# A change to a kernel

A Trainium2 kernel in raw Bass. Each change is traced through the code before it is run; then its result is given, and at the end why.

## The inputs

From the reference program:

~~~python
kernel_name = 'mk_hybrid_d1_jaxref_r4_f2c84c'
~~~

The reference program's inputs, by name, type and shape:

~~~text
L0_attn_a_X: float32 [4, 2048, 256]
L0_attn_a_q_proj: float32 [256, 256]
L0_attn_a_k_proj: float32 [256, 256]
L0_attn_a_v_proj: float32 [256, 256]
L0_attn_a_o_proj: float32 [256, 256]
L0_attn_b_W_k: float32 [256, 256]
L0_attn_b_W_v: float32 [256, 256]
L0_attn_b_W_c: float32 [256, 256]
L0_attn_b_leaky_key_beta: float32 [1, 16, 1, 1]
L0_attn_b_key_scale: float32 [1, 16, 1, 1]
L0_attn_b_v_coef: float32 [1, 16, 1, 1]
L0_attn_b_val_scale: float32 [1, 16, 1, 1]
L0_ffn_W_r: float32 [256, 256]
L0_ffn_W_k: float32 [256, 256]
L0_ffn_W_v: float32 [256, 256]
L0_ffn_mu_r: float32 [256]
L0_ffn_mu_k: float32 [256]
~~~

## The kernel

This version passes the check below. Parts that the changes do not touch are left out, as marked.

~~~python
from contextlib import ExitStack
import concourse.bass as bass
from concourse import mybir
F32 = mybir.dt.float32
BF16 = mybir.dt.bfloat16
I32 = mybir.dt.int32
ACT = mybir.ActivationFunctionType
ALU = mybir.AluOpType
AX_X = mybir.AxisListType.X
P = 128
B, S, D, H = 4, 2048, 256, 16
DK = D // H
KT = D // P
NT = S // P
CH = 512
NCH = S // CH
TB = CH // P
HG = 4
NHG = H // HG
HS = 32
EPS = 1e-5
# ... lines 22 to 34 left out
RSQRT_MAGIC = 0x5F3759DF
WQ, WK, WV, WO, FR, FK, FV, BK, BV, BC = range(10)
# ... lines 37 to 50 left out
GB = 3
# ... lines 52 to 54 left out
NP_BUF = 4
# ... lines 56 to 58 left out
    for i, bk in enumerate(BANKS):
# ... lines 60 to 69 left out
LAST_GROUP = [max(i // GB for st, _, _ in VALUE_SETS for i, u in st if u[0] == qc) for qc in range(NCH)]
TURN_GROUP = [min(g + 3, NG - 1) for g in LAST_GROUP]
LOADS = len(PART_RUNS) + 2
# ... lines 73 to 84 stand in the diff
    with ExitStack() as ctx:
        def sb(name, shape, dt=F32):
            return ctx.enter_context(nc.sbuf_tensor(name, shape, dt))
        def sem(name):
            return ctx.enter_context(nc.semaphore(name))
        part_d = {"A": nc.dram_tensor("part_a", (2, 3 * DK, H, S), BF16, kind="Internal").ap(),
                  "B": nc.dram_tensor("part_b", (1, 3 * DK, H, S), BF16, kind="Internal").ap()}
        rows_d = nc.dram_tensor("max_rows", (2, 3, HG * S), BF16, kind="Internal").ap()
        wT = sb("wT", [P, 10, KT, D])
        x_res = sb("x_res", [P, NT, D])
        xnT = sb("xnT", [P, KT, S + 4])
# ... lines 96 to 101 left out
        ident = sb("ident", [P, P])
# ... lines 103 to 105 left out
        head_sel = sb("head_sel", [P, KT, H], BF16)
# ... lines 107 to 111 left out
        decay = sb("decay", [P, KT])
        v_coef = sb("v_coef", [P, KT])
        mu = sb("mu", [P, 2, KT])
        ln_st = sb("ln_st", [P, TB, 6])
        ln_mv = sb("ln_mv", [P, TB, 2])
        nw_v = sb("nw_v", [P, P])
        nw_y = sb("nw_y", [P, P])
        nw_u = sb("nw_u", [P, P])
# ... lines 120 to 144 left out
        kT = high[:, 0:KT * S].rearrange("p (k n) -> p k n", k=KT)
        vT = high[:, KT * S:2 * KT * S].rearrange("p (k n) -> p k n", k=KT)
        w_nat = high[:, 0:10 * 512].rearrange("p (w m d) -> p w m d", w=10, m=KT)
        xnt_a = [o_tok[:, TB * i:TB * (i + 1), :] for i in range(2)]
        sq_k, sq_v = (o_tok[:, TB * i:TB * (i + 1), :].rearrange("p t d -> p (t d)") for i in range(2))
# ... lines 150 to 160 stand in the diff
        def tok_bank(bk0, tb):
            return ps[:, bk0 + tb // 2, (tb % 2) * D:(tb % 2 + 1) * D]
# ... lines 163 to 173 left out
        s_x = [sem(f"x_loaded{c}") for c in range(NCH)]
        s_dve = sem("vector_step")
        s_ln = {k: sem(f"ln_{k}_ready") for k in ("a", "ffn", "b")}
        s_lnT = {k: sem(f"ln_{k}_transposed") for k in ("a", "ffn", "b")}
        s_lnC = {k: sem(f"ln_{k}_channel_major") for k in ("a", "ffn", "b")}
# ... lines 179 to 185 stand in the diff
        s_nrm = sem("norms_in_psum")
        s_nmax = sem("norm_max")
        s_flc = sem("flag_column")
        s_flr = sem("flag_row")
        s_fl = sem("flags_ready")
# ... lines 191 to 193 left out
        s_res = sem("attention_residual")
# ... lines 195 to 203 left out
        s_x2 = sem("ffn_residual")
        s_kb = sem("b_keys_in_psum")
        s_kraw = sem("b_keys_copied")
        s_vb = sem("b_values_in_psum")
        s_vraw = sem("b_values_copied")
        s_scan = sem("b_keys_decayed")
        s_vd = sem("b_value_difference")
        s_vm = sem("b_values_mixed")
        s_kt = sem("b_keys_token_major")
        s_vt = sem("b_values_token_major")
        s_sqk = sem("b_key_squares")
        s_sqv = sem("b_value_squares")
        s_kn = sem("b_keys_normed")
        s_vall = sem("b_values_normed")
# ... lines 218 to 224 stand in the diff
        att = {}
        for a in "AB":
            att[a] = {n: sem(f"{n}_{a}") for n in (
                "kq0", "kq1", "scores", "probs", "p_free", "vst",
                "o_ev", "o_T", "o_free", "o_step", "mx_scores", "mx_used", "mx_col", "mx_T", "mx_step", "mx_row",
                "mx_dma")}
        def held(eng):
            eng.sem_inc(s_held, 1)
# ... lines 233 to 236 left out
        def _(sp):
# ... lines 238 to 253 left out
            def load_parts(a, u, hg, cols):
                for side, r, part, n in PART_RUNS:
                    src = part_d[a][(1 - side) if a == "A" else 0, part * DK:(part + n) * DK,
                                    bass.ds(hg * HG, HG), cols]
                    dst = stage[r * DK:(r + n) * DK, 2 * u + side, :].rearrange("e (j n) -> e j n", j=HG)[:, :, cols]
                    sp.dma_start(dst, src).then_inc(att[a][f"kq{u}"], 16)
# ... lines 260 to 283 left out
            def attend(a, b):
                with sp.Fori(0, NHG // 2) as g:
                    inst = b * NHG + g * 2
                    maxima_rows(a, 0, g * 2, inst)
                    load_group(a, 1, g * 2 + 1, inst + 1)
                    maxima_rows(a, 1, g * 2 + 1, inst + 1)
                    with sp.If(g < NHG // 2 - 1):
                        load_group(a, 0, at_most(g * 2 + 2, NHG - 1), inst + 2)
            def store_part(a, side, m, i, c, done):
                for r in range(3):
                    sp.dma_start(part_d[a][side, r * DK:(r + 1) * DK, m * (H // KT):(m + 1) * (H // KT),
                                           c * CH:(c + 1) * CH].rearrange("e h n -> h e n"),
                                 parts[i][:, r, :]).then_inc(done, 16)
            def load_x(b, c):
                sp.dma_start(x_res[:, TB * c:TB * (c + 1), :],
                             x_d[bass.ds(b, 1), c].rearrange("o p t d -> (o p) t d")).then_inc(s_x[c], 16)
            x_d = t["X"].rearrange("b (c t p) d -> b c p t d", p=P, t=TB)
            out_d = out.rearrange("b (c t p) d -> b c p t d", p=P, t=TB)
            for c in range(NCH):
                load_x(0, c)
# ... lines 304 to 315 stand in the diff
                sp.wait_ge(s_vraw, (b + 1) * NCH)
                sp.wait_ge(s_x2, b * 2 * NCH + NCH)
                held(sp)
# ... lines 319 to 329 stand in the diff
                for c in range(NCH):
                    sp.wait_ge(s_x2, b * 2 * NCH + NCH + c + 1)
                    sp.dma_start(out_d[bass.ds(b, 1), c].rearrange("o p t d -> (o p) t d"),
                                 x_res[:, TB * c:TB * (c + 1), :]).then_inc(s_out[c], 16)
# ... lines 334 to 336 left out
            for c in range(NCH):
                sp.wait_ge(s_out[c], B * 16)
        @block.gpsimd
        def _(pool):
            steps = [0]
            def step(ins):
                steps[0] += 1
                ins.then_inc(s_pool, 1)
            def settle():
                pool.wait_ge(s_pool, steps[0])
# ... lines 347 to 368 left out
            step(pool.affine_select(out=head_sel[:, :, :], in_=head_sel[:, :, :], compare_op=ALU.is_ge, fill=0.0,
                                    base=0, pattern=[[P, KT], [-DK, H]], channel_multiplier=1))
# ... lines 371 to 373 left out
            step(pool.affine_select(out=head_sel[:, :, :], in_=head_sel[:, :, :], compare_op=ALU.is_ge, fill=0.0,
                                    base=DK - 1, pattern=[[-P, KT], [DK, H]], channel_multiplier=-1))
            step(pool.affine_select(out=sel_ch[:, :], in_=sel_ch[:, :], compare_op=ALU.is_ge, fill=0.0,
                                    base=DK - 1, pattern=[[-1, D]], channel_multiplier=DK))
# ... lines 378 to 388 stand in the diff
                sm = att[a]
                for u in range(2):
                    inst = b * NHG + g * 2 + u
                    pool.wait_ge(sm["p_free"], (inst + 1) * NG)
                    held(pool)
                    pool.tensor_copy(
                        v_st[:, u, :, :, 0:DK],
                        v_all[:, :, bass.ds((g * 2 + u) * HG * DK, HG * DK)]
                        .rearrange("p t (j e) -> p t j e", j=HG)).then_inc(sm["vst"], 1)
            def mix(b, p):
                for c in range(NCH):
                    f = b * 2 * NCH + p * NCH + c
                    pool.wait_ge(s_lnC["ffn"], f + 1)
                    now, before = xnT[:, :, c * CH + 1:c * CH + 1 + CH], xnT[:, :, c * CH:c * CH + CH]
                    if c >= 1:
                        pool.wait_ge(s_xr, f)
                    pool.tensor_tensor(x_diff, now, before, ALU.subtract).then_inc(s_diff, 1)
                    pool.wait_ge(s_relu, f + 1)
                    pool.tensor_tensor(k_act, k_act, k_act, ALU.mult).then_inc(s_kact, 1)
# ... lines 408 to 417 stand in the diff
                    attend("A", b, g)
                mix(b, 0)
                for c in range(NCH):
                    e = b * NCH + c
                    pool.wait_ge(s_vraw, b * NCH + min(c + 2, NCH))
                    held(pool)
                    if c >= 1:
                        pool.wait_ge(s_vm, e)
# ... lines 426 to 441 left out
        def _(act):
            for i in range(10):
                act.wait_ge(s_wt_ps, i + 1)
                nc.scalar.copy(wT[:, i].rearrange("p k n -> p (k n)"), ps[:, i % 8, :]).then_inc(s_wt, 1)
# ... lines 446 to 449 left out
            nc.scalar.activation(head_row[:, 0:2, :], head_row[:, 0:2, :], ACT.Exp,
                                 scale=EXP_SCALING).then_inc(s_hp, 1)
# ... lines 452 to 464 stand in the diff
                        nc.scalar.activation(
# ... lines 466 to 471 stand in the diff
                def o_copy(c):
                    channel_major(oT, 0, s_oTp, f0 + c + 1, s_oTc)
                def b_inputs(c):
                    cols = slice(c * CH, (c + 1) * CH)
# ... lines 476 to 479 left out
                for c in range(NCH):
# ... lines 481 to 485 left out
                    nc.scalar.activation(k_act, ps[:, 0:2, :], ACT.Relu).then_inc(s_relu, 1)
                    act.wait_ge(s_rp, f + 1)
                    if c >= 1:
                        act.wait_ge(s_x2, f)
                    nc.scalar.activation(r_gate.rearrange("p t d -> p (t d)"), bank2(6),
                                         ACT.Sigmoid).then_inc(s_sig, 1)
# ... lines 492 to 500 stand in the diff
                        act.wait_ge(s_nrm, e)
                    for i in range(4):
                        act.wait_ge(s_qk, e * 4 + i + 1)
                        if c >= 1:
# ... lines 505 to 536 stand in the diff
            for a in "AB":
                pe.sem_inc(att[a]["p_free"], P_FREE_0)
            pe.wait_ge(s_const, 1)
            pe.wait_ge(s_w, 160)
            for i in range(10):
                if i >= 8:
                    pe.wait_ge(s_wt, i - 7)
                for kt in range(KT):
                    for m in range(KT):
                        last = pe.transpose(ps[:, i % 8, kt * D + m * P:kt * D + (m + 1) * P],
# ... lines 547 to 556 left out
            def to_channels(bk, src):
                for kt in range(KT):
                    for tb in range(TB):
                        last = pe.transpose(ps[:, bk + kt, tb * P:(tb + 1) * P], src[:, tb, kt * P:(kt + 1) * P],
                                            ident[:, :])
                return last
            def to_tokens(bk, src):
                for tb in range(TB):
                    for kt in range(KT):
                        last = pe.transpose(tok_bank(bk, tb)[:, kt * P:(kt + 1) * P],
                                            src[:, kt, tb * P:(tb + 1) * P], ident[:, :])
                return last
            def project_channels(bk, w, m, src):
                for kt in range(KT):
                    last = pe.matmul(ps[:, bk, :], wT[:, w, kt, m * P:(m + 1) * P], src[:, kt, :],
                                     start=(kt == 0), stop=(kt == KT - 1))
                return last
            def project_tokens(bk, w, src):
                for tb in range(TB):
                    for kt in range(KT):
                        last = pe.matmul(tok_bank(bk, tb), src[:, kt, tb * P:(tb + 1) * P], wT[:, w, kt, :],
                                         start=(kt == 0), stop=(kt == KT - 1))
                return last
            def row_maxima(a, u, j, n):
# ... lines 581 to 590 stand in the diff
                                         start=True, stop=True)
                        if diag:
                            last = pe.matmul(o[:, w - P:w], ident_b[:, :], mask_qk[a][:, :], start=False, stop=True,
                                             skip_group_check=True)
                    last.then_inc(sm["mx_scores"], 1)
                pe.wait_ge(sm["mx_col"], n + 1)
                pe.transpose(ps[0:NT, 6, 0:P], row_max[:, :], ident[:, :]).then_inc(sm["mx_T"], 1)
                pe.wait_ge(sm["mx_dma"], (n + 1) * 48)
            def attend(a, b):
# ... lines 600 to 658 left out
                with pe.Fori(0, NHG // 2) as g:
                    for u in range(2):
# ... lines 661 to 676 left out
                        for gi in range(NG):
                            ahead(gi)
                            products(u, inst, gi)
# ... lines 680 to 685 stand in the diff
                def o_turn(c):
                    pe.wait_ge(att["AB"[p]]["o_free"], ((b + 1) * NHG - 1) * NCH + c + 3)
                    if c >= 2:
                        pe.wait_ge(s_x2, f0 + c - 1)
                    to_channels(0, o_tok[:, TB * c:TB * (c + 1), :]).then_inc(s_oTp, 1)
                def o_project(c):
                    pe.wait_ge(s_oTc, f0 + c + 1)
                    if c >= 1:
                        pe.wait_ge(s_res, f0 + c)
                    project_tokens(2, WO if p == 0 else BC, oT).then_inc(s_oproj, 1)
# ... lines 696 to 732 left out
                for c in range(NCH):
# ... lines 734 to 740 left out
                        b_turn(c - 1)
                    ffn_out(c)
# ... lines 743 to 757 stand in the diff
                    xc = xnT[:, :, c * CH + 1:c * CH + 1 + CH]
                    pe.wait_ge(s_lnC["a"], e + 1)
# ... lines 760 to 766 stand in the diff
                        pe.wait_ge(s_vcopy, e)
                    project_tokens(6, WV, xc).then_inc(s_v, 1)
                    pe.wait_ge(s_h, e * 4 + 4)
                    if c + 1 < NCH:
                        pe.wait_ge(s_lnC["a"], e + 2)
                    else:
# ... lines 773 to 779 stand in the diff
                held(pe)
                pe.matmul(ps[0:1, 0, 0:H], fl_col[:, :], ident[0:H, 0:H], start=True, stop=True).then_inc(s_flr, 1)
                pe.wait_ge(s_fl, b + 1)
# ... lines 783 to 813 stand in the diff
        def _(dve):
            for a in "AB":
                dve.sem_inc(att[a]["o_free"], 2)
# ... lines 817 to 820 left out
            nc.vector.tensor_tensor(head_row[:, 2, :], head_row[:, 0, :], head_row[:, 0, :],
                                    ALU.mult).then_inc(s_hp, 1)
            dve.wait_ge(s_hp, 5)
            nc.vector.tensor_scalar(flags["B"][:, 0:H], head_row[:, 2, :], SAFE, None, ALU.is_gt)
# ... lines 825 to 827 left out
            nc.vector.tensor_scalar(flags["B"][:, H:H + NHG], fl_any[:, :], SAFE, None, ALU.is_gt)
            dve.wait_ge(s_hp_ps, 1)
            for kt in range(KT):
                nc.vector.tensor_copy(decay[:, kt:kt + 1], ps[:, 0, 2 * kt:2 * kt + 1])
                nc.vector.tensor_copy(v_coef[:, kt:kt + 1], ps[:, 0, 2 * kt + 1:2 * kt + 2])
# ... lines 833 to 881 stand in the diff
                    sm = att[a]
# ... lines 883 to 889 stand in the diff
                    nc.vector.tensor_tensor(row_max[:, :], pmax[:, 0, :], pmax[:, 1, :],
                                            ALU.max).then_inc(sm["mx_col"], 1)
                    dve.wait_ge(sm["mx_T"], n + 1)
                    mt = ps[0:NT, 6, 0:P]
                    nc.vector.tensor_scalar(m_part[0][:, :], mt, -1.0, None, ALU.mult).then_inc(sm["mx_step"], 1)
                    dve.wait_ge(sm["mx_step"], n * 3 + 1)
                    nc.vector.scalar_tensor_tensor(m_rest[:, :], mt, -1.0, m_part[0][:, :], ALU.mult,
                                                   ALU.subtract).then_inc(sm["mx_step"], 1)
# ... lines 898 to 902 left out
                def attend(a):
# ... lines 904 to 913 left out
                                    dve.sem_inc(sm["mx_used"], NMP)
# ... lines 915 to 918 left out
                            dve.sem_inc(sm["mx_used"], NMP * HG)
# ... lines 920 to 940 left out
                    with dve.Fori(0, NHG // 2) as g:
                        for u in range(2):
# ... lines 943 to 947 left out
                            else:
# ... lines 949 to 954 stand in the diff
                        return x_res[:, TB * c:TB * (c + 1), :].rearrange("p t d -> p (t d)")
                    def attention_residual(c):
                        dve.wait_ge(s_oproj, f0 + c + 1)
                        nc.vector.tensor_tensor(chunk(c), chunk(c), bank2(2), ALU.add).then_inc(s_res, 1)
                        dve.wait_ge(s_res, f0 + c + 1)
                        layernorm(c, "ffn", f0 + c, xnt[0], min(c, 1))
                    def token_shift(c):
                        f = f0 + c
                        dve.wait_ge(s_diff, f + 1)
                        before = xnT[:, :, c * CH:c * CH + CH]
# ... lines 965 to 974 left out
                    def ffn_residual(c):
# ... lines 976 to 979 left out
                        step(nc.vector.tensor_tensor(gate, gate, bank2(0), ALU.mult))
                        settle()
                        nc.vector.tensor_tensor(chunk(c), chunk(c), gate, ALU.add).then_inc(s_x2, 1)
                        dve.wait_ge(s_x2, f + 1)
# ... lines 984 to 1010 stand in the diff
                step(nc.vector.tensor_reduce(n_top[:, :], n_max[:, :, :], AX_X, ALU.max))
                settle()
                step(nc.vector.tensor_tensor(fl_prod[:, :], n_top[:, 0:1], n_top[:, 1:2], ALU.mult))
                settle()
                nc.vector.tensor_scalar(fl_col[:, :], fl_prod[:, :], 1.1 * SCALE["A"] ** 2, SAFE * SAFE, ALU.mult,
                                        ALU.is_gt).then_inc(s_flc, 1)
                dve.wait_ge(s_flr, b + 1)
                nc.vector.tensor_copy(flags["A"][:, 0:H], ps[0:1, 0, 0:H])
                step(nc.vector.tensor_reduce(fl_any[:, :], ps[0:1, 0, 0:H].rearrange("o (g j) -> o g j", j=HG), AX_X,
                                             ALU.max))
                settle()
                held(dve)
                nc.vector.tensor_copy(flags["A"][:, H:H + NHG], fl_any[:, :]).then_inc(s_fl, 1)
                dve.wait_ge(s_fl, b + 1)
# ... lines 1025 to 1055 stand in the diff
                    for side, (ready, sq) in enumerate(((s_sqk, sq_k), (s_sqv, sq_v))):
                        dve.wait_ge(ready, e + 1)
                        step(nc.vector.tensor_reduce(nw_v[:, side * nh:(side + 1) * nh],
                                                     sq.rearrange("p (g e) -> p g e", e=DK), AX_X, ALU.add))
# ... lines 1060 to 1073 left out
                    settle()
                    if c >= 1:
                        dve.wait_ge(s_knT, 2 * e)
# ... lines 1077 to 1093 stand in the diff
                    if c + 2 < NCH:
                        scan(c + 2)
# ... lines 1096 to 1126 left out
~~~

## The check

Each version is built for the chip and then run in the instruction-level simulator with its race detector on. The run must end, and the outputs must be finite and agree with the reference within bounds. A version can fail by a data race, a semaphore race, a deadlock, NaN or inf, wrong values, a read of memory that it has not written, or a refusal by the build. The simulator fills memory that was never written with NaN and refuses most reads of bytes that still belong to an earlier tile.

## Change 1, to the kernel above

~~~diff
--- before.py
+++ after.py
@@ -73,12 +73,14 @@
 LOADS_0 = NCH * len(PART_RUNS) + 2
 KQ0 = 16 * (LOADS_0 + (NHG // 2 - 1) * LOADS)
 assert NG % 2 == 0 and 2 * NG % NP_BUF == 0
+MAX_GB = 2
+MAX_BUF = 2 * GB // MAX_GB
 MAX_PIECES = []
 for _qb in range(NT):
     _n = _qb // TB + 1
-    MAX_PIECES.append((_qb, 0, min(_n, GB)))
-    if _n > GB:
-        MAX_PIECES.append((_qb, GB, _n - GB))
+    MAX_PIECES.append((_qb, 0, min(_n, MAX_GB)))
+    if _n > MAX_GB:
+        MAX_PIECES.append((_qb, MAX_GB, _n - MAX_GB))
 NMP = len(MAX_PIECES)
 DVE_STEPS = 1024
 def hybrid_kernel(nc, t, out):
@@ -150,11 +152,11 @@
         kn_tok = o_tok[:, 2 * TB:3 * TB, :]
         v_mix = o_tok[:, 3 * TB:4 * TB, :].rearrange("p t d -> p (t d)").rearrange("p (k n) -> p k n", k=KT)
         pf = probs[:, :, :].rearrange("p a n -> p (a n)")
-        parts = [pf[:, i * 768:(i + 1) * 768].bitcast(BF16).rearrange("p (r n) -> p r n", r=3) for i in range(4)]
+        parts = [pf[:, at:at + 768].bitcast(BF16).rearrange("p (r n) -> p r n", r=3) for at in (0, 768, 4608, 5376)]
+        oT = pf[:, 1536:2560].rearrange("p (k n) -> p k n", k=KT)
+        v_diff = oT
         rest = [pf[:, 3072 + i * CH:3072 + (i + 1) * CH] for i in range(2)]
-        oT = pf[:, 4096:5120].rearrange("p (k n) -> p k n", k=KT)
-        v_diff = oT
-        sq_b = [pf[:, 5120 + i * 256:5376 + i * 256].bitcast(BF16) for i in range(4)]
+        sq_b = [pf[:, at:at + 256].bitcast(BF16) for at in (2560, 2816, 4096, 4352)]
         ps = ctx.enter_context(nc.psum_tensor("ps", [P, 8, CH], F32))
         def bank2(i):
             return ps[:, i:i + 2, :].rearrange("p a n -> p (a n)")
@@ -179,7 +181,8 @@
         s_qk = sem("qk_in_psum")
         s_h = sem("qk_high_part")
         s_r1 = sem("qk_rest")
-        s_ml = sem("qk_low_parts")
+        s_mid = sem("qk_mid_part")
+        s_low = sem("qk_low_part")
         s_parts = [sem(f"qk_stored{i}") for i in range(4)]
         s_v = sem("v_in_psum")
         s_vcopy = sem("v_copied")
@@ -218,7 +221,8 @@
         s_knT = sem("b_keys_channel_major")
         s_hB = sem("b_key_high_part")
         s_r1B = sem("b_key_rest")
-        s_mlB = sem("b_key_low_parts")
+        s_midB = sem("b_key_mid_part")
+        s_lowB = sem("b_key_low_part")
         s_partsB = [sem(f"b_key_stored{i}") for i in range(2)]
         s_out = [sem(f"out_stored{c}") for c in range(NCH)]
         s_held = sem("wait_passed")
@@ -304,12 +308,17 @@
             with sp.Fori(0, B) as b:
                 load_rows("A", 0)
                 for c in range(NCH):
-                    for i in range(4):
-                        sp.wait_ge(s_ml, (b * NCH + c) * 8 + 2 * i + 2)
-                        store_part("A", i // 2, i % 2, i, c, s_parts[i])
-                    for i in range(4):
-                        sp.wait_ge(s_parts[i], (b * NCH + c + 1) * 48)
-                    load_parts("A", 0, 0, slice(c * CH, (c + 1) * CH))
+                    for m in range(KT):
+                        for side in range(2):
+                            i = 2 * m + side
+                            sp.wait_ge(s_low, (b * NCH + c) * 4 + i + 1)
+                            store_part("A", side, m, i, c, s_parts[i])
+                        if m == 0:
+                            for side in range(2):
+                                sp.wait_ge(s_parts[side], (b * NCH + c + 1) * 48)
+                            load_parts("A", 0, 0, slice(c * CH, (c + 1) * CH))
+                for i in range(4):
+                    sp.wait_ge(s_parts[i], (b + 1) * NCH * 48)
                 sp.wait_ge(s_fl, b + 1)
                 held(sp)
                 attend("A", b)
@@ -319,11 +328,12 @@
                 load_rows("B", 0)
                 for c in range(NCH):
                     for i in range(2):
-                        sp.wait_ge(s_mlB, (b * NCH + c) * 4 + 2 * i + 2)
+                        sp.wait_ge(s_lowB, (b * NCH + c) * 2 + i + 1)
                         store_part("B", 0, i, 2 * (c % 2) + i, c, s_partsB[i])
-                    for i in range(2):
-                        sp.wait_ge(s_partsB[i], (b * NCH + c + 1) * 48)
-                    load_parts("B", 0, 0, slice(c * CH, (c + 1) * CH))
+                        if i == 0:
+                            sp.wait_ge(s_partsB[0], (b * NCH + c + 1) * 48)
+                            load_parts("B", 0, 0, slice(c * CH, (c + 1) * CH))
+                sp.wait_ge(s_partsB[1], (b + 1) * NCH * 48)
                 sp.wait_ge(s_vall, (b + 1) * NCH)
                 held(sp)
                 attend("B", b)
@@ -378,11 +388,8 @@
             step(pool.tensor_copy(ident_b[:, :], ident[:, :]))
             settle()
             pool.sem_inc(s_const, 1)
-            def low_parts(done, rest_ready, base, i, buf):
-                pool.wait_ge(rest_ready, base + i + 1)
-                held(pool)
-                pool.tensor_copy(parts[buf][:, 1, :], rest[i % 2]).then_inc(done, 1)
-                pool.wait_ge(done, 2 * (base + i) + 1)
+            def low_part(mid_ready, base, i, buf, done):
+                pool.wait_ge(mid_ready, base + i + 1)
                 pool.tensor_tensor(parts[buf][:, 2, :], rest[i % 2], parts[buf][:, 1, :],
                                    ALU.subtract).then_inc(done, 1)
             def attend(a, b, g):
@@ -408,10 +415,10 @@
             with pool.Fori(0, B) as b:
                 def low_keys(c):
                     for i in range(2):
-                        low_parts(s_mlB, s_r1B, (b * NCH + c) * 2, i, 2 * (c % 2) + i)
+                        low_part(s_midB, (b * NCH + c) * 2, i, 2 * (c % 2) + i, s_lowB)
                 for c in range(NCH):
                     for i in range(4):
-                        low_parts(s_ml, s_r1, (b * NCH + c) * 4, i, i)
+                        low_part(s_mid, (b * NCH + c) * 4, i, i, s_low)
                 pool.wait_ge(s_vcopy, (b + 1) * NCH)
                 held(pool)
                 with pool.Fori(0, NHG // 2) as g:
@@ -452,13 +459,19 @@
             def channel_major(dst, pair, ready, want, done):
                 act.wait_ge(ready, want)
                 nc.scalar.copy(dst, ps[:, pair:pair + 2, :]).then_inc(done, 1)
+            def mid_part(rest_ready, base, i, buf, done):
+                act.wait_ge(rest_ready, base + i + 1)
+                nc.scalar.copy(parts[buf][:, 1, :], rest[i % 2]).then_inc(done, 1)
             def ln_copy(kind, n, pair, dst):
                 channel_major(dst, pair, s_lnT[kind], n + 1, s_lnC[kind])
-            def attend(a, b, g):
+            def attend(a, b, g, stored):
                 sm = att[a]
                 for u in range(2):
                     inst = b * NHG + g * 2 + u
                     for gi, grp in enumerate(GROUPS):
+                        if u == 0 and gi == NP_BUF - 1:
+                            for done, want in stored:
+                                act.wait_ge(done, want)
                         act.wait_ge(sm["scores"], inst * NG + gi + 1)
                         act.wait_ge(sm["p_free"], P_FREE_0 + inst * NG + gi + 1 - NP_BUF)
                         w = len(grp) * CH
@@ -466,6 +479,11 @@
                             probs[:, (u * NG + gi) % NP_BUF, 0:w],
                             ps[:, GB * (gi % 2):GB * (gi % 2) + len(grp), :].rearrange("p a n -> p (a n)"),
                             ACT.Exp, scale=SCALE[a]).then_inc(sm["probs"], 1)
+            def b_squares(b, c):
+                act.wait_ge(s_kt, b * NCH + c + 1)
+                nc.scalar.activation(sq_k, bank2(2), ACT.Square).then_inc(s_sqk, 1)
+                act.wait_ge(s_vt, b * NCH + c + 1)
+                nc.scalar.activation(sq_v, bank2(0), ACT.Square).then_inc(s_sqv, 1)
             def mix(b, p):
                 f0 = b * 2 * NCH + p * NCH
                 e0 = b * NCH
@@ -492,9 +510,10 @@
                     if p == 0 and c >= 1:
                         b_inputs(c - 1)
                 if p == 0:
+                    b_squares(b, 0)
                     b_inputs(NCH - 1)
             with act.Fori(0, B) as b:
-                ln_copy("a", b * NCH, 0, xnT[:, :, 1:1 + CH])
+                ln_copy("a", b * NCH, 4, xnT[:, :, 1:1 + CH])
                 for c in range(NCH):
                     e = b * NCH + c
                     if c >= 1:
@@ -505,32 +524,39 @@
                             act.wait_ge(s_parts[i], e * 48)
                         nc.scalar.copy(parts[i][:, 0, :], ps[:, 2 + i, :])
                         nc.scalar.activation(sq_b[i], ps[:, 2 + i, :], ACT.Square).then_inc(s_h, 1)
+                        if i >= 1:
+                            mid_part(s_r1, e * 4, i - 1, i - 1, s_mid)
                     if c + 1 < NCH:
                         ln_copy("a", e + 1, 0, xnT[:, :, (c + 1) * CH + 1:(c + 2) * CH + 1])
+                    mid_part(s_r1, e * 4, 3, 3, s_mid)
                     act.wait_ge(s_v, e + 1)
                     nc.scalar.copy(v_all[:, TB * c:TB * (c + 1), :].rearrange("p t d -> p (t d)"),
                                    bank2(6)).then_inc(s_vcopy, 1)
-                act.wait_ge(s_fl, b + 1)
+                act.wait_ge(s_low, (b + 1) * NCH * 4)
                 held(act)
                 with act.Fori(0, NHG // 2) as g:
-                    attend("A", b, g)
+                    attend("A", b, g, [(s_parts[i], (b + 1) * NCH * 48) for i in (2, 3)])
                 mix(b, 0)
-                for c in range(NCH + 1):
+                for c in range(1, NCH + 2):
                     e = b * NCH + c
                     if c < NCH:
-                        act.wait_ge(s_kt, e + 1)
-                        nc.scalar.activation(sq_k, bank2(0), ACT.Square).then_inc(s_sqk, 1)
-                        act.wait_ge(s_vt, e + 1)
-                        nc.scalar.activation(sq_v, bank2(2), ACT.Square).then_inc(s_sqv, 1)
-                    if c >= 1:
-                        side = 2 * ((c - 1) % 2)
+                        b_squares(b, c)
+                    if c <= NCH:
+                        buf = 2 * ((c - 1) % 2)
                         for i in range(2):
                             act.wait_ge(s_knT, (e - 1) * 2 + i + 1)
                             if c >= 3:
                                 act.wait_ge(s_partsB[i], (e - 2) * 48)
-                            nc.scalar.copy(parts[side + i][:, 0, :], ps[:, 4 + side + i, :]).then_inc(s_hB, 1)
+                            nc.scalar.copy(parts[buf + i][:, 0, :], ps[:, 4 + buf + i, :]).then_inc(s_hB, 1)
+                    if c >= 2:
+                        for i in range(2):
+                            mid_part(s_r1B, (e - 2) * 2, i, 2 * (c % 2) + i, s_midB)
+                for i in range(2):
+                    act.wait_ge(s_partsB[i], (b + 1) * NCH * 48 - 48)
+                act.wait_ge(s_lowB, (b + 1) * NCH * 2)
+                held(act)
                 with act.Fori(0, NHG // 2) as g:
-                    attend("B", b, g)
+                    attend("B", b, g, [(s_partsB[i], (b + 1) * NCH * 48) for i in range(2)])
                 mix(b, 1)
         @block.tensor
         def _(pe):
@@ -581,10 +607,10 @@
                 sm = att[a]
                 kk, qq = (stage[0:KROWS, 2 * u + s, j * S:(j + 1) * S] for s in range(2))
                 for i, (qb, b0, nb) in enumerate(MAX_PIECES):
-                    if i >= 2:
-                        pe.wait_ge(sm["mx_used"], n * NMP + i - 1)
+                    if i >= MAX_BUF:
+                        pe.wait_ge(sm["mx_used"], n * NMP + i + 1 - MAX_BUF)
                     for bk in range(b0, b0 + nb):
-                        o = ps[:, GB * (i % 2) + bk - b0, :]
+                        o = ps[:, MAX_GB * (i % MAX_BUF) + bk - b0, :]
                         w = min(CH, (qb + 1) * P - bk * CH)
                         diag = (bk == qb // TB)
                         last = pe.matmul(o[:, 0:w], qq[:, qb * P:(qb + 1) * P], kk[:, bk * CH:bk * CH + w],
@@ -680,6 +706,20 @@
                             for qc in range(NCH):
                                 if gi == TURN_GROUP[qc]:
                                     turn(inst, qc)
+            def b_tokens(b, c):
+                e = b * NCH + c
+                pe.wait_ge(s_scan, e + 1)
+                if c == 0:
+                    pe.wait_ge(s_res, b * 2 * NCH + NCH)
+                else:
+                    pe.wait_ge(s_kn, e)
+                to_tokens(2, kT[:, :, c * CH:(c + 1) * CH]).then_inc(s_kt, 1)
+                pe.wait_ge(s_vm, e + 1)
+                if c == 0:
+                    pe.wait_ge(s_x2, b * 2 * NCH + NCH)
+                else:
+                    pe.wait_ge(s_vall, e)
+                to_tokens(0, v_mix).then_inc(s_vt, 1)
             def mix(b, p):
                 f0 = b * 2 * NCH + p * NCH
                 e0 = b * NCH
@@ -743,15 +783,18 @@
                     if p == 0 and c >= 1:
                         b_project(c - 1)
                 if p == 0:
+                    b_tokens(b, 0)
                     b_turn(NCH - 1)
                     b_project(NCH - 1)
             with pe.Fori(0, B) as b:
                 def a_turn(c):
                     e = b * NCH + c
                     pe.wait_ge(s_ln["a"], e + 1)
+                    if c == 1:
+                        pe.wait_ge(s_r1, e * 4 - 3)
                     if c >= 2:
                         pe.wait_ge(s_nmax, e - 1)
-                    to_channels(0, xnt_a[c % 2]).then_inc(s_lnT["a"], 1)
+                    to_channels(0 if c else 4, xnt_a[c % 2]).then_inc(s_lnT["a"], 1)
                 a_turn(0)
                 for c in range(NCH):
                     e = b * NCH + c
@@ -760,7 +803,7 @@
                     for i in range(4):
                         if c >= 1:
                             pe.wait_ge(s_r1, (e - 1) * 4 + i + 1)
-                        project_channels(2 + i, WQ + i // 2, i % 2, xc).then_inc(s_qk, 1)
+                        project_channels(2 + i, WQ + i % 2, i // 2, xc).then_inc(s_qk, 1)
                     if c + 1 < NCH:
                         a_turn(c + 1)
                     if c >= 1:
@@ -773,7 +816,7 @@
                         pe.wait_ge(s_nmax, e)
                     for side in range(2):
                         for kt in range(KT):
-                            last = pe.matmul(ps[0:H, side, :], head_sel[:, kt, :], sq_b[side * 2 + kt],
+                            last = pe.matmul(ps[0:H, side, :], head_sel[:, kt, :], sq_b[2 * kt + side],
                                              start=(kt == 0), stop=(kt == KT - 1))
                     last.then_inc(s_nrm, 1)
                 pe.wait_ge(s_flc, b + 1)
@@ -783,31 +826,21 @@
                 held(pe)
                 attend("A", b)
                 mix(b, 0)
-                for c in range(NCH + 1):
+                for c in range(1, NCH + 1):
                     e = b * NCH + c
                     if c < NCH:
-                        pe.wait_ge(s_scan, e + 1)
-                        if c == 0:
-                            pe.wait_ge(s_x2, b * 2 * NCH + NCH)
-                        else:
-                            pe.wait_ge(s_kn, e)
-                        to_tokens(0, kT[:, :, c * CH:(c + 1) * CH]).then_inc(s_kt, 1)
-                        pe.wait_ge(s_vm, e + 1)
-                        if c >= 1:
-                            pe.wait_ge(s_vall, e)
-                        to_tokens(2, v_mix).then_inc(s_vt, 1)
-                    if c >= 1:
-                        pe.wait_ge(s_kn, e)
-                        if c == 1:
-                            pe.wait_ge(s_vraw, (b + 1) * NCH)
-                        for kt in range(KT):
-                            if c >= 3:
-                                pe.wait_ge(s_r1B, (e - 3) * 2 + kt + 1)
-                            bk = 4 + 2 * ((c - 1) % 2) + kt
-                            for tb in range(TB):
-                                last = pe.transpose(ps[:, bk, tb * P:(tb + 1) * P],
-                                                    kn_tok[:, tb, kt * P:(kt + 1) * P], ident[:, :])
-                            last.then_inc(s_knT, 1)
+                        b_tokens(b, c)
+                    pe.wait_ge(s_kn, e)
+                    if c == 1:
+                        pe.wait_ge(s_vraw, (b + 1) * NCH)
+                    for kt in range(KT):
+                        if c >= 3:
+                            pe.wait_ge(s_r1B, (e - 3) * 2 + kt + 1)
+                        bk = 4 + 2 * ((c - 1) % 2) + kt
+                        for tb in range(TB):
+                            last = pe.transpose(ps[:, bk, tb * P:(tb + 1) * P],
+                                                kn_tok[:, tb, kt * P:(kt + 1) * P], ident[:, :])
+                        last.then_inc(s_knT, 1)
                 attend("B", b)
                 mix(b, 1)
         @block.vector
@@ -833,49 +866,56 @@
             nc.vector.tensor_copy(scale_row[:, :, :].rearrange("p k h -> p (k h)"),
                                   ps[:, 1, 0:2 * H]).then_inc(s_setup, 1)
             dve.wait_ge(s_setup, 1)
+            steps, base = [0], [0]
+            def step(ins):
+                steps[0] += 1
+                ins.then_inc(s_dve, 1)
+            def settle():
+                dve.wait_ge(s_dve, base[0] + steps[0])
+            def rsqrt(n):
+                v, y, w = nw_v[:, 0:n], nw_y[:, 0:n], nw_u[:, 0:n]
+                step(nc.vector.tensor_scalar(y.bitcast(I32), v.bitcast(I32), 1, None, ALU.arith_shift_right))
+                settle()
+                step(nc.vector.tensor_scalar(y.bitcast(I32), y.bitcast(I32), -1.0, float(RSQRT_MAGIC), ALU.mult,
+                                             ALU.add))
+                settle()
+                for _ in range(3):
+                    step(nc.vector.tensor_tensor(w, y, y, ALU.mult))
+                    settle()
+                    step(nc.vector.scalar_tensor_tensor(w, w, -0.5, v, ALU.mult, ALU.mult))
+                    settle()
+                    step(nc.vector.scalar_tensor_tensor(y, w, 1.5, y, ALU.add, ALU.mult))
+                    settle()
+            def layernorm(c, kind, n, dst, before):
+                for tb in range(TB):
+                    step(nc.vector.bn_stats(ln_st[:, tb, :], x_res[:, TB * c + tb, :]))
+                settle()
+                held(dve)
+                for tb in range(TB):
+                    step(nc.vector.bn_aggr(ln_mv[:, tb, :], ln_st[:, tb, :]))
+                settle()
+                step(nc.vector.tensor_scalar(nw_v[:, 0:TB], ln_mv[:, :, 1], EPS, None, ALU.add))
+                settle()
+                rsqrt(TB)
+                if before:
+                    dve.wait_ge(s_lnT[kind], n + 1 - before)
+                for tb in range(TB):
+                    last = nc.vector.tensor_scalar(dst[:, tb, :], x_res[:, TB * c + tb, :],
+                                                   ln_mv[:, tb, 0:1], nw_y[:, tb:tb + 1], ALU.subtract, ALU.mult)
+                last.then_inc(s_ln[kind], 1)
+                dve.wait_ge(s_ln[kind], n + 1)
+            def a_layernorm(b, c):
+                dve.wait_ge(s_x[c], (b + 1) * 16)
+                layernorm(c, "a", b * NCH + c, xnt_a[c % 2], 2 if c >= 2 else 0)
+            for c in range(2):
+                a_layernorm(0, c)
+            steps_before = steps[0]
             with dve.Fori(0, B) as b:
-                steps = [0]
-                def step(ins):
-                    steps[0] += 1
-                    ins.then_inc(s_dve, 1)
-                def settle():
-                    dve.wait_ge(s_dve, b * DVE_STEPS + steps[0])
-                def rsqrt(n):
-                    v, y, w = nw_v[:, 0:n], nw_y[:, 0:n], nw_u[:, 0:n]
-                    step(nc.vector.tensor_scalar(y.bitcast(I32), v.bitcast(I32), 1, None, ALU.arith_shift_right))
-                    settle()
-                    step(nc.vector.tensor_scalar(y.bitcast(I32), y.bitcast(I32), -1.0, float(RSQRT_MAGIC), ALU.mult,
-                                                 ALU.add))
-                    settle()
-                    for _ in range(3):
-                        step(nc.vector.tensor_tensor(w, y, y, ALU.mult))
-                        settle()
-                        step(nc.vector.scalar_tensor_tensor(w, w, -0.5, v, ALU.mult, ALU.mult))
-                        settle()
-                        step(nc.vector.scalar_tensor_tensor(y, w, 1.5, y, ALU.add, ALU.mult))
-                        settle()
-                def layernorm(c, kind, n, dst, before):
-                    for tb in range(TB):
-                        step(nc.vector.bn_stats(ln_st[:, tb, :], x_res[:, TB * c + tb, :]))
-                    settle()
-                    held(dve)
-                    for tb in range(TB):
-                        step(nc.vector.bn_aggr(ln_mv[:, tb, :], ln_st[:, tb, :]))
-                    settle()
-                    step(nc.vector.tensor_scalar(nw_v[:, 0:TB], ln_mv[:, :, 1], EPS, None, ALU.add))
-                    settle()
-                    rsqrt(TB)
-                    if before:
-                        dve.wait_ge(s_lnT[kind], n + 1 - before)
-                    for tb in range(TB):
-                        last = nc.vector.tensor_scalar(dst[:, tb, :], x_res[:, TB * c + tb, :],
-                                                       ln_mv[:, tb, 0:1], nw_y[:, tb:tb + 1], ALU.subtract, ALU.mult)
-                    last.then_inc(s_ln[kind], 1)
-                    dve.wait_ge(s_ln[kind], n + 1)
+                steps[0], base[0] = 0, b * DVE_STEPS + steps_before
                 def split_rest(bk, buf, high_ready, base, i, done, low_done, low_before):
                     dve.wait_ge(high_ready, base + i + 1)
                     if low_before:
-                        dve.wait_ge(low_done, 2 * (base + i) - 2)
+                        dve.wait_ge(low_done, base + i - 1)
                     nc.vector.tensor_tensor(rest[i % 2], ps[:, bk, :], parts[buf][:, 0, :],
                                             ALU.subtract).then_inc(done, 1)
                 def row_maxima(a, n):
@@ -883,7 +923,8 @@
                     for i, (qb, b0, nb) in enumerate(MAX_PIECES):
                         dve.wait_ge(sm["mx_scores"], n * NMP + i + 1)
                         w = min((b0 + nb) * CH, (qb + 1) * P) - b0 * CH
-                        src = ps[:, GB * (i % 2):GB * (i % 2) + nb, :].rearrange("p a n -> p (a n)")[:, 0:w]
+                        at = MAX_GB * (i % MAX_BUF)
+                        src = ps[:, at:at + nb, :].rearrange("p a n -> p (a n)")[:, 0:w]
                         nc.vector.tensor_reduce(pmax[:, 1 if b0 else 0, qb:qb + 1], src, AX_X,
                                                 ALU.max).then_inc(sm["mx_used"], 1)
                     dve.wait_ge(sm["mx_used"], (n + 1) * NMP)
@@ -949,6 +990,31 @@
                                 with dve.If(g < NHG // 2 - 1):
                                     begin(at_most(hg + 1, NHG - 1))
                             output(hg, NCH - 1)
+                def scan(c):
+                    e = b * NCH + c
+                    cols = slice(c * CH, (c + 1) * CH)
+                    dve.wait_ge(s_kraw, e + 1)
+                    if c >= 1:
+                        dve.wait_ge(s_scan, e)
+                    for kt in range(KT):
+                        last = nc.vector.tensor_tensor_scan(
+                            kT[:, kt, cols], decay[:, kt:kt + 1].to_broadcast([P, CH]), kT[:, kt, cols],
+                            0.0 if c == 0 else kT[:, kt, c * CH - 1:c * CH], ALU.mult, ALU.add)
+                    last.then_inc(s_scan, 1)
+                def mix_values(c):
+                    e = b * NCH + c
+                    dve.wait_ge(s_vd, e + 1)
+                    if c >= 1:
+                        dve.wait_ge(s_vt, e)
+                    n = CH if c + 1 < NCH else CH - 1
+                    for kt in range(KT):
+                        last = nc.vector.scalar_tensor_tensor(
+                            v_mix[:, kt, 0:n], v_diff[:, kt, 0:n], v_coef[:, kt:kt + 1],
+                            vT[:, kt, c * CH + 1:c * CH + 1 + n], ALU.mult, ALU.add)
+                        if n < CH:
+                            last = nc.vector.tensor_scalar(v_mix[:, kt, n:CH], v_diff[:, kt, n:CH],
+                                                           v_coef[:, kt:kt + 1], None, ALU.mult)
+                    last.then_inc(s_vm, 1)
                 def mix(p):
                     f0 = b * 2 * NCH + p * NCH
                     def chunk(c):
@@ -984,27 +1050,33 @@
                     def b_layernorm(c):
                         layernorm(c, "b", b * NCH + c, xnt[1], min(c, 1))
                     attention_residual(0)
-                    attention_residual(1)
                     for c in range(NCH):
                         token_shift(c)
                         if p == 0 and c >= 1:
                             b_layernorm(c - 1)
-                        if 2 <= c + 1 < NCH:
+                        if c + 1 < NCH:
                             attention_residual(c + 1)
+                        elif p == 0:
+                            scan(0)
+                            scan(1)
+                            mix_values(0)
+                        else:
+                            now = steps[0]
+                            with dve.If(b < B - 1):
+                                for n in range(2):
+                                    a_layernorm(b + 1, n)
+                                held(dve)
+                            with dve.Else():
+                                dve.sem_inc(s_dve, steps[0] - now)
                         ffn_residual(c)
                     if p == 0:
                         b_layernorm(NCH - 1)
-                def a_layernorm(c):
-                    dve.wait_ge(s_x[c], (b + 1) * 16)
-                    layernorm(c, "a", b * NCH + c, xnt_a[c % 2], 2 if c >= 2 else 0)
-                a_layernorm(0)
-                a_layernorm(1)
                 for c in range(NCH):
                     e = b * NCH + c
                     for i in range(4):
-                        split_rest(2 + i, i, s_h, e * 4, i, s_r1, s_ml, low_before=(c >= 1 or i >= 2))
+                        split_rest(2 + i, i, s_h, e * 4, i, s_r1, s_low, low_before=(c >= 1 or i >= 2))
                     if c + 2 < NCH:
-                        a_layernorm(c + 2)
+                        a_layernorm(b, c + 2)
                     dve.wait_ge(s_nrm, e + 1)
                     nc.vector.tensor_reduce(n_max[:, :, c:c + 1], ps[0:H, 0:2, :], AX_X, ALU.max).then_inc(s_nmax, 1)
                 dve.wait_ge(s_nmax, (b + 1) * NCH)
@@ -1025,31 +1097,6 @@
                 held(dve)
                 attend("A")
                 mix(0)
-                def scan(c):
-                    e = b * NCH + c
-                    cols = slice(c * CH, (c + 1) * CH)
-                    dve.wait_ge(s_kraw, e + 1)
-                    if c >= 1:
-                        dve.wait_ge(s_scan, e)
-                    for kt in range(KT):
-                        last = nc.vector.tensor_tensor_scan(
-                            kT[:, kt, cols], decay[:, kt:kt + 1].to_broadcast([P, CH]), kT[:, kt, cols],
-                            0.0 if c == 0 else kT[:, kt, c * CH - 1:c * CH], ALU.mult, ALU.add)
-                    last.then_inc(s_scan, 1)
-                def mix_values(c):
-                    e = b * NCH + c
-                    dve.wait_ge(s_vd, e + 1)
-                    if c >= 1:
-                        dve.wait_ge(s_vt, e)
-                    n = CH if c + 1 < NCH else CH - 1
-                    for kt in range(KT):
-                        last = nc.vector.scalar_tensor_tensor(
-                            v_mix[:, kt, 0:n], v_diff[:, kt, 0:n], v_coef[:, kt:kt + 1],
-                            vT[:, kt, c * CH + 1:c * CH + 1 + n], ALU.mult, ALU.add)
-                        if n < CH:
-                            last = nc.vector.tensor_scalar(v_mix[:, kt, n:CH], v_diff[:, kt, n:CH],
-                                                           v_coef[:, kt:kt + 1], None, ALU.mult)
-                    last.then_inc(s_vm, 1)
                 def norm(c):
                     e = b * NCH + c
                     nh = TB * H
@@ -1077,17 +1124,14 @@
                     for side, (dst, done) in enumerate(((kn_tok, s_kn), (v_all[:, TB * c:TB * (c + 1), :], s_vall))):
                         last = nc.vector.tensor_tensor(
                             dst.rearrange("p t (h e) -> p (t h) e", e=DK),
-                            bank2(2 * side).rearrange("p (g e) -> p g e", e=DK),
+                            bank2(2 - 2 * side).rearrange("p (g e) -> p g e", e=DK),
                             nw_y[:, side * nh:(side + 1) * nh].unsqueeze(2).to_broadcast([P, nh, DK]), ALU.mult)
                         last.then_inc(done, 1)
                 def split_keys(c):
                     e = b * NCH + c
                     buf = 2 * (c % 2)
                     for i in range(2):
-                        split_rest(4 + buf + i, buf + i, s_hB, e * 2, i, s_r1B, s_mlB, low_before=(c >= 1))
-                scan(0)
-                mix_values(0)
-                scan(1)
+                        split_rest(4 + buf + i, buf + i, s_hB, e * 2, i, s_r1B, s_lowB, low_before=(c >= 1))
                 mix_values(1)
                 for c in range(NCH):
                     norm(c)
~~~

### Trace

1. The diff, in order.
- `MAX_GB = 2`, `MAX_BUF = 3`: row-maxima pieces of two banks, three slots (banks 0-5).
- `probs` aliases: `parts` at 0, 768, 4608, 5376; `oT`/`v_diff` at 1536; `sq_b` at 2560, 2816, 4096, 4352; `rest` unchanged.
- Semaphores: `s_ml`/`s_mlB` become `s_mid`+`s_low` and `s_midB`+`s_lowB`.
- SP: stores ordered by m then side, with fewer waits on `s_parts` and `s_partsB`.
- Pool: keeps only the low part.
- ACT: takes the mid part; `attend` gains `stored` waits; `b_squares`; the B loop runs 1..5.
- PE: piece slots, `b_tokens`, `a_turn(0)` on banks 4-5, projection order, norm operands.
- DVE: helpers hoisted, next batch's `a_layernorm` inside `mix(1)`, `scan`/`mix_values` earlier, k/v banks swapped.

2. Layout. `probs` has four slots of 1536 floats. Slot 0 holds parts 0,1 (0-1536). Slot 1 holds `oT` (1536-2560) and two `sq_b` (to 3072). Slot 2 holds `rest` (3072-4096) and two `sq_b` (to 4608). Slot 3 holds parts 2,3 (to 6144). Nothing overlaps.

3. Row maxima. Piece 3 reuses banks 0-1 and waits `mx_used >= n*NMP + 1`, which is piece 0. DVE reads `at = 2*(i%3)`, the same slot. Bank 6 stays for `mx_T`. The initial fill of `pmax` is left out; the new pieces write more of side 1 than before, so coverage only grows.

4. Q/K order. `WQ + i % 2, i // 2` makes i = 2m+side. SP stores `i = 2 * m + side`, and the norms use `sq_b[2*kt+side]`. These agree. Group 0 is heads 0-3, all in m = 0, so loading after the m = 0 stores is enough; SP waits for all four before `attend`.

5. A-phase chain, chunk 0. ACT copies i=0 and i=1, then mid 0 waits `s_r1 >= 1`. DVE split 2 waits `s_low >= 1`, which Pool gives after mid 0; split 3 waits 2. Mid 3 follows `ln_copy` of chunk 1, which needs `a_turn(1)`, which needs `s_r1 >= 1`. Chunk 1's split 0 waits 3 and split 1 waits 4, both available. The last chunk skips `ln_copy` and finishes. No cycle.

6. Can a store counter of A be met early? ACT waits `s_parts[i] >= e*48` before rewriting a buffer, and that write leads through mid and low to the next store. So chunk c+1's increments come after the wait. The final waits are for the total, 192 at b = 0.

7. PSUM for `a_turn(0)`. The next batch's `s_ln["a"]` now fires before `ffn_residual(3)` reads banks 0-1, so the move to banks 4-5 matters. `a_turn(1)` on banks 0-1 waits for this batch's first `s_r1`, issued on DVE after that residual. ACT's `ln_copy("a", b * NCH, 4, ...)` matches, and projections into 4-5 follow `s_lnC`.

8. Does `a_layernorm(b + 1, n)` deadlock with SP? DVE waits `s_x[0]`, while SP's output loop waits for `s_x2` chunk by chunk. The three lines after the output store are left out, and they hold the reload; inside that loop, chunk 0's reload needs only chunk 0's residual. The printed lines show no cycle. Destination `o_tok` 0-7 is free, since DVE passed `s_oproj` of chunk 3. The Else branch adds the same step count, so `s_dve` agrees.

9. Early B work. At c = 3, DVE needs `s_kraw` 2 and `s_vd` 1; both follow from `b_inputs(1)` at c = 2 and Pool's finished `mix`. `b_tokens(b, 0)` waits `s_scan`, `s_res` (banks 2-3) and `s_x2` (banks 0-1), and ACT's `b_squares` follows. `norm` reads `bank2(2 - 2 * side)`: k at 2, v at 0, matching.

10. B stores. `s_partsB[0]` is waited by SP in every chunk. For i = 1 that wait is gone from the loop: only `sp.wait_ge(s_partsB[1], (b + 1) * NCH * 48)` remains after it. Can two chunks' i = 1 stores be in flight on one semaphore? ACT at c = 3 waits `s_partsB[1] >= 48` before `mid_part` of chunk 1, and chunk 1's store needs that mid, so it is ordered. At c = 4 ACT waits 96 before mid of chunk 2. Also ordered.

11. The last trip, c = 5. The block with `s_partsB` is under `if c <= NCH`, so it is skipped. `mid_part` of chunk 3 runs with no wait for chunk 2's store. Pool's low part raises `s_lowB` to 8, and SP may issue chunk 3's i = 1 store, which adds 48 to `s_partsB[1]`. Between the two i = 1 stores SP waits for `s_partsB[0]` and `s_lowB` only; none of these is a wait on `s_partsB[1]`, which counts chunk 2's i = 1 store.

12. Only after those mids does ACT execute `act.wait_ge(s_partsB[i], (b + 1) * NCH * 48 - 48)`, for i = 1 a wait for 144 at b = 0. Increments reaching 144 may be 48 from each of chunks 0-2, or fewer from chunk 2 and some from chunk 3. The Trainium skill's DMA page says completion is not FIFO per issuing engine, and that two DMAs in flight on one semaphore can satisfy a wait before the earlier one lands. The wait guards `parts[1]` in slot 0, which the first B `probs` write overwrites.

13. Does something else order that write? Scores depend on `kq0` loads, which follow `s_partsB[0]`; chunk 2's i = 1 count on `s_partsB[1]` is not on that path. The full-count wait in `attend` for 192 comes only at `gi == NP_BUF - 1`, after slot 0 is written. So among ACT's waits on `s_partsB[1]` the ambiguous wait is the only guard.

14. Ranking. The A chain, layout and bank moves close. The hidden reload in step 8 is a lesser doubt. The partial wait for 144 on `s_partsB[1]`, unordered with chunk 3's increments, is present in every batch; a detector judging ordering should report it, though real timing would usually have chunk 2's store land first. The forecast is a semaphore race there, with a pass possible if queue order is credited to the two stores.

Verdict before the run: it fails with a semaphore race (chance of passing: 38 in 100).

### Result

The version failed with a semaphore race.

~~~text
SemaphoreRace: SP (I-618) increments semaphore 174:b_key_stored1 from 144 to 160 and is not ordered after Activation (I-2349)'s wait for it >= 144, which can be met by SP (I-596) (incremented it to 112), SP (I-597) (incremented it to 128), SP (I-598) (incremented it to 144) and also by SP (I-597) (incremented it to 128), SP (I-598) (incremented it to 144) and this update: on hardware the wait may pass after either.
~~~

## Trying a fix

Steps 11 and 12 found it: semaphore 174 is `s_partsB[1]`; I-596 to I-598 are chunk 2's store, I-618 belongs to chunk 3's, I-2349 is ACT's wait for 144. SP must wait for the previous store before issuing the next, without delaying ACT's mid copies.

~~~diff
--- before.py
+++ after.py
@@ -330,4 +330,6 @@
                     for i in range(2):
                         sp.wait_ge(s_lowB, (b * NCH + c) * 2 + i + 1)
+                        if i == 1 and c >= 1:
+                            sp.wait_ge(s_partsB[1], (b * NCH + c) * 48)
                         store_part("B", 0, i, 2 * (c % 2) + i, c, s_partsB[i])
                         if i == 0:
~~~

Chunk 3's increments now come after SP's wait for 144, so after all three increments of chunk 2 that ACT's wait counts. No counter or buffer changes. The awaited store is already issued and needs nothing later, so no cycle arises. `s_partsB[0]` already has such a wait, and the A stores are ordered by ACT's waits. The remaining risk is a second fault that this race hid, such as the early layernorm's reload. Chance of passing: 80 in 100.

The patched version passed the check.

The run confirms that SP's wait orders the stores for the check; the patched version was not run on a chip. The patch cures the race. At chunks 1 and 2 the new wait repeats what ACT's `(e - 2) * 48` waits already order. "SP must wait" is too strong: ACT's wait for 144 placed before its last mids would also order them, but it would hold those mids back.

## Why change 1 failed

The rule behind the message: an increment that a wait for at least a count leaves out, and that could fill in for one it counts, must be ordered after that wait, or after the increments it counts. Before the change, SP waited for both stores of a chunk before it issued the next chunk's.

The trace in hindsight. Steps 10 to 12 decided it, and they hold. Step 13's "the only guard" looks at ACT's waits alone, with PE and SP lines left out, and the overwrite of `parts[1]` assumes a first group wide enough, also left out. Step 14's "pass possible if queue order is credited" did not come about. Steps 8 and 9 rested partly on left-out reload and `b_inputs` lines; the patched version leaves those DVE and PE changes as they are, which settles those doubts for the check only.

To carry over. When a change removes a per-chunk wait between DMA stores that share a semaphore, check each remaining wait for less than the full count: a later store's increments must not be able to fill in for an earlier store still in flight.
